# A change to a kernel

A Trainium2 kernel in raw Bass for eight cores. Each change is traced through the code before it is run; then its result is given, and at the end why.

## The inputs

The reference program's inputs, by name, type and shape, before any split over the cores:

~~~text
x: float32 [2, 1024, 256]
cond_1024: float32 [2, 256]
L0_cond_wi: float32 [256, 256]
L0_cond_ni: float32 [256]
L0_cond_wf: float32 [256, 256]
L0_cond_nf: float32 [256]
L0_cond_wg: float32 [256, 256]
L0_cond_ng: float32 [256]
L0_cond_wo: float32 [256, 256]
L0_cond_no_: float32 [256]
L0_cond_gn: float32 [256]
L0_cond_wm1: float32 [2048, 256]
L0_cond_nm1: float32 [256]
L0_cond_wm2: float32 [256, 1024]
L0_cond_nm2: float32 [1024]
L0_cond_wa0: float32 [256, 256]
L0_cond_na0: float32 [256]
L0_cond_wa1: float32 [1792, 256]
L0_cond_na1: float32 [256]
L0_cond_wa2: float32 [256, 896]
L0_cond_na2: float32 [896]
L0_cond_wa3: float32 [1536, 256]
L0_cond_ba3: float32 [1536]
L0_cond_na3: float32 [256]
L0_cond_wr: float32 [1536]
L0_cond_wa4: float32 [1536, 1536]
L0_cond_ba4: float32 [1536]
L0_cond_na4: float32 [1536]
L1_cond_Wqkv: float32 [256, 768]
L1_cond_bqkv: float32 [768]
L1_cond_Wproj: float32 [256, 256]
L1_cond_bproj: float32 [256]
L1_cond_W1: float32 [256, 1024]
L1_cond_b1: float32 [1024]
L1_cond_W2: float32 [1024, 256]
L1_cond_b2: float32 [256]
L1_cond_Wt: float32 [256, 1536]
L1_cond_bt: float32 [1536]
L1_cond_g1: float32 [256]
L1_cond_be1: float32 [256]
L1_cond_g2: float32 [256]
L1_cond_be2: float32 [256]
L2_cond_g1: float32 [256]
L2_cond_w_ada1: float32 [512, 256]
L2_cond_b_ada1: float32 [512]
L2_cond_w_qkv: float32 [768, 256]
L2_cond_b_qkv: float32 [768]
L2_cond_w_proj: float32 [256, 256]
L2_cond_b_proj: float32 [256]
L2_cond_g2: float32 [256]
L2_cond_w_ada2: float32 [512, 256]
L2_cond_b_ada2: float32 [512]
L2_cond_w_fc1: float32 [1024, 256]
L2_cond_b_fc1: float32 [1024]
L2_cond_w_fc2: float32 [256, 1024]
L2_cond_b_fc2: float32 [256]
L3_cond_norm1_w: float32 [256]
L3_cond_film1_w: float32 [256, 512]
L3_cond_film1_b: float32 [512]
L3_cond_q_w: float32 [256, 256]
L3_cond_q_b: float32 [256]
L3_cond_k_w: float32 [256, 256]
L3_cond_k_b: float32 [256]
L3_cond_v_w: float32 [256, 256]
L3_cond_v_b: float32 [256]
L3_cond_proj_w: float32 [256, 256]
L3_cond_proj_b: float32 [256]
L3_cond_norm2_w: float32 [256]
L3_cond_film2_w: float32 [256, 512]
L3_cond_film2_b: float32 [512]
L3_cond_mlp_w1: float32 [256, 1024]
L3_cond_mlp_b1: float32 [1024]
L3_cond_mlp_w2: float32 [1024, 256]
L3_cond_mlp_b2: float32 [256]
~~~

## The kernel

This version passes the check below. Parts that the changes do not touch are left out, as marked.

~~~python
from contextlib import ExitStack
import numpy as np
import concourse.bass as bass
from concourse import mybir
F32 = mybir.dt.float32
BF16 = mybir.dt.bfloat16
ACT = mybir.ActivationFunctionType
ALU = mybir.AluOpType
AX = mybir.AxisListType
NCORES, BATCHES = 8, 2
GROUP = NCORES // BATCHES
P = 128
B, L, D = 1, 1024, 256
# ... lines 14 to 17 left out
TB = L // P
# ... lines 19 to 23 left out
H, HD = 16, 16
HG = 4
NG = B * H // HG
OUT6 = 6 * D
ADA_H = 64 * ((int(D * 4.0 * 2 / 3) + 255) // 64)
BANK = 512
# ... lines 30 to 64 left out
STACKS = 3
# ... lines 66 to 73 left out
        self.sem, self.base = sem, 0
    def upto(self, n):
        return self.sem, self.base + n
class Counts:
# ... lines 78 to 84 left out
    def close(self, **reached):
        for n, k in reached.items():
            self._all[n].base += k
class Chain:
    def __init__(self, count):
        self.sem, self.n = count.sem, 0
# ... lines 91 to 110 left out
    def bf16(self, *shape):
        return self._take(shape, BF16)
# ... lines 113 to 126 left out
def condition(nc, m, S, io):
# ... lines 128 to 150 left out
    KO = OUT6 // P
    col, col_tmp, ada_cols, cst = a.f32(KO), a.f32(KO), a.f32(3, KO), a.f32(16)
# ... lines 153 to 181 left out
    def steps(tag, *names):
# ... lines 183 to 209 left out
    with nc.Block() as block:
# ... lines 211 to 274 left out
        def _(act):
# ... lines 276 to 279 left out
            def weight_scaling(i, known):
                w, t = part(SMALL[i])
                act.wait_ge(*scales.upto(known))
                nc.scalar.activation(w, w, ACT.Copy, scale=wscale[:, i:i + 1]).then_inc(scaled.sem, 1)
# ... lines 284 to 288 left out
            def big_scaling(i):
                act.wait_ge(*scales.upto(4))
                nc.scalar.activation(big[i], big[i], ACT.Copy, scale=wscale[:, 4:5]).then_inc(scaled.sem, 1)
# ... lines 292 to 295 left out
            def ints(tag):
                k = ADA_IN_OUT[tag][0]
                begin(act, tag, "ints")
                nc.scalar.activation(xT_u[:, 0:k // P, :], m.ps[:, TURN:TURN + k // P * B].rearrange("p (k b) -> p k b", b=B),
                                     ACT.Copy, bias=-MAGIC).then_inc(row_step.sem, 1)
# ... lines 301 to 320 left out
            nc.scalar.activation(m.cond_ints, m.ps[:, C_TURN:C_TURN + KD], ACT.Copy, bias=-MAGIC).then_inc(cols_ready.sem, 1)
# ... lines 322 to 339 left out
            for name in W0_SCALED:
                i = names0.index(name)
                raw = layer_w[i][0] if name != "up" else w_small[:, pool_part.stop:W0["up"][0] + W0["up"][1]]
                nc.scalar.activation(raw, raw, ACT.Copy, scale=w_scale[:, i:i + 1]).then_inc(w_scaled.sem, 1)
# ... lines 344 to 428 left out
        def _(dve):
# ... lines 430 to 455 left out
            def before_product(tag):
# ... lines 457 to 464 left out
                nc.vector.tensor_reduce(st[0:B, 3:4], x, AX.X, ALU.max, apply_absolute_value=True).then_inc(row_step.sem, 1)
# ... lines 466 to 484 left out
            def column_squares(tag):
                begin(dve, tag, "squares")
                link(nc.vector.tensor_tensor(col_tmp, col, col, ALU.mult))
                nc.vector.tensor_reduce(cst[:, 0:1], col_tmp, AX.X, ALU.add).then_inc(row_step.sem, 1)
# ... lines 489 to 610 left out
    S.close(rows_in=16, w_absum=len(absum_parts), w_sums_mm=1, w_scales=1, w_scaled=len(W0))
class LaterParams:
    PARTS = [("Wt", 0), ("Wt", 1), ("Wt", 2), ("film1", 0), ("film2", 0), ("ada1", 0), ("ada2", 0)]
    def __init__(self, nc, m, S, io, a):
# ... lines 615 to 618 left out
        two = lambda ap: ap.rearrange("b (i d) -> b i d", i=2)
# ... lines 620 to 700 left out
    def read_row(self, act, j, bank):
        name = self.PARTS[j][0]
        act.wait_ge(*self.mm.upto(j + 1))
        scale = self.small[0:B, 5 + int(name[-1]):6 + int(name[-1])] if name.startswith("ada") else 1.0
        for h, (to, plus) in enumerate(self.targets(j)):
# ... lines 706 to 734 left out
    def close(self, S):
        S.close(params_out=16)
# ... lines 737 to 760 left out
def hgrn_gates(nc, m, S, g, io):
# ... lines 762 to 773 left out
    FILLS = [("rows", n) for n in range(6)] + [("row", j) for j in range(BESIDE)] + [("sums", 0)]
# ... lines 775 to 778 left out
    def wait_free(eng, x):
        n = slot_of[x] - 2
        if n >= 0:
            what, j = FILLS[n]
            eng.wait_ge(*{"rows": ints_ready, "row": later.read, "sums": later.scales}[what].upto(j + 1))
    w3 = m.w[:, 0:3 * KD * D].rearrange("p (w k n) -> p w k n", w=3, k=KD)
    norm = [m.srow[:, w * D:(w + 1) * D] for w in range(3)]
    with nc.Block() as block:
# ... lines 787 to 863 left out
        def _(pe):
            def turn(c):
# ... lines 866 to 902 left out
        def _(act):
# ... lines 904 to 915 left out
            for c in range(CH):
                for w, func, out in ((0, ACT.Silu, g.i), (2, ACT.Silu, g.g), (1, ACT.Sigmoid, g.f)):
                    for t in range(CT):
                        act.wait_ge(*gates_mm.upto(CT * c + (t if w < 2 else t // 2 * 2 + 1) + 1))
                        at = t * BANK + w * D if w < 2 else CT * BANK + t * D
                        nc.scalar.activation(out[:, c * CT + t, :], m.ps[:, at:at + D], func,
                                             scale=dq[:, c, w, t:t + 1]).then_inc(gates_read.sem, 1)
# ... lines 923 to 927 left out
    S.close(var_ready=CH, rstd_ready=CH, quant_ready=3 * CH, turned=6 * CH, ints_ready=6 * CH, gates_mm=T,
            gates_read=3 * T, film_ready=CH, weighted=2 * CH)
    return later
def hgrn_scan(nc, m, S, g, later):
    chan_mm, chan_ready, scanned, back_mm, normed, var_ready, rstd_ready = S(
# ... lines 933 to 952 left out
    with nc.Block() as block:
# ... lines 954 to 957 left out
        def _(dve):
# ... lines 959 to 970 left out
            for c in range(CH):
# ... lines 972 to 992 left out
                last.then_inc(normed.sem, 1)
                dve.wait_ge(*normed.upto(c + 1))
# ... lines 995 to 1042 left out
        def _(pe):
# ... lines 1044 to 1053 left out
            def to_tokens(c):
                pe.wait_ge(*scanned.upto(KD * (c + 1)))
                if c:
                    pe.wait_ge(*normed.upto(c))
# ... lines 1058 to 1073 left out
        def _(act):
            def channels(c):
                if c >= 2:
                    act.wait_ge(*scanned.upto(KD * (c - 1)))
                for k in range(KD):
                    for j, dst in enumerate((fT, iT)):
                        act.wait_ge(*chan_mm.upto(4 * c + 2 * k + j + 1))
                        nc.scalar.activation(dst[:, c % 2, k, :], m.ps[:, j * BANK:(j + 1) * BANK],
                                             ACT.Copy).then_inc(chan_ready.sem, 1)
# ... lines 1083 to 1091 left out
    S.close(chan_mm=4 * CH, chan_ready=4 * CH, scanned=KD * CH, back_mm=CH, normed=CH, var_ready=2 * CH,
            rstd_ready=2 * CH, quant_ready=CH, turned=2 * CH, ints_ready=2 * CH, out_mm=T, out_ready=T - CT, added=CH - 1)
# ... lines 1094 to 1100 left out
        bank = (6 + k) * BANK
# ... lines 1102 to 1121 left out
def rows_read(nc, m, act, att, c, out_mm, out_ready, added, dq=None):
    if c >= 2:
        act.wait_ge(*added.upto(c - 1))
    for t in range(CT):
        act.wait_ge(*out_mm.upto(CT * c + t // 2 * 2 + 2))
        at = 2 * BANK + t * D
        scale = 1.0 if dq is None else dq[:, c % 2, t:t + 1]
        nc.scalar.activation(att[:, c % 2, t, :], m.ps[:, at:at + D], ACT.Copy, scale=scale).then_inc(out_ready.sem, 1)
# ... lines 1130 to 1156 left out
def ternary_mlp(nc, m, S, io, layer):
# ... lines 1158 to 1193 left out
    fills = {}
    def add_fill(x):
        fills[x] = 2 * len(fills)
# ... lines 1197 to 1211 left out
    with nc.Block() as block:
# ... lines 1213 to 1216 left out
        def _(dve):
# ... lines 1218 to 1232 left out
            def row_film(c):
# ... lines 1234 to 1239 left out
                scale, shift = m.param(b, scale_row), m.param(b, shift_row)
# ... lines 1241 to 1275 left out
            def hidden_row(i):
                c, t, p = i // CT, i % CT, i % 2
                scale = dq[:, c % 2, t:t + 1]
# ... lines 1279 to 1352 left out
        def _(pool):
# ... lines 1354 to 1372 left out
            def shift_rows(c):
                rows = u[:, c % 2, :, :]
                pool.wait_ge(*film_ready.upto(c))
                pool.tensor_tensor(rows, rows, over_tiles(m.param(c * CT // TB, shift_row)), ALU.add).then_inc(weighted.sem, 1)
# ... lines 1377 to 1417 left out
        def _(pe):
# ... lines 1419 to 1434 left out
            def up(i, part):
                c, t = i // CT, i % CT
                if t == 0 and part == 0:
                    pe.wait_ge(*ints_ready.upto(fills["rows", c] + KD))
# ... lines 1439 to 1449 left out
            def down(i):
                pe.wait_ge(*ints_ready.upto(fills["hidden", i] + 2))
# ... lines 1452 to 1472 left out
        def _(act):
            def read_bank(dst, n, done, upto):
                act.wait_ge(*done.upto(upto))
                bank = (4 + n % 2) * BANK
                nc.scalar.activation(dst, m.ps[:, bank:bank + BANK], ACT.Copy, bias=-MAGIC).then_inc(ints_ready.sem, 1)
# ... lines 1478 to 1495 left out
            def activate(i):
                c, t, p = i // CT, i % CT, i % 2
                if gated:
# ... lines 1499 to 1501 left out
                    nc.scalar.activation(pre[:, p, :], m.ps[:, 0:2 * BANK], ACT.Silu,
                                         scale=dq[:, c % 2, t:t + 1]).then_inc(gate_ready.sem, 1)
# ... lines 1504 to 1516 left out
            def read_out(i):
# ... lines 1518 to 1521 left out
                nc.scalar.activation(att[:, i % 4, :], m.ps[:, at:at + D], ACT.Copy, scale=hdq[:, i % SCALES, :]).then_inc(out_ready.sem, 1)
            def round_hidden(i):
                act.wait_ge(*hid_scale.upto(i + 1))
                nc.scalar.activation(hid_u[:, i % HIDDEN, :], hid_u[:, i % HIDDEN, :], ACT.Copy, bias=MAGIC,
                                     scale=hcq[:, i % 2, :]).then_inc(hid_quant.sem, 1)
            def high_weights():
                act.wait_ge(*raw_in.upto(16))
                nc.scalar.activation(qkv_high, qkv_raw, ACT.Copy).then_inc(w_high.sem, 1)
# ... lines 1530 to 1556 left out
    S.close(w_high=1, next_in_qkv=16, hid_scale=T, film_ready=CH - 1, row_ss=CT * n_norm, weighted=CH - 1, rstd2_ready=n_norm, var_ready=CH - 1, rstd_ready=CH - 1, quant_ready=CH - 1, turned=2 * CH,
            ints_ready=2 * CH + 2 * T, up_mm=n_up * T,
            gate_ready=T, hid_ready=T if gated else 0, hid_var=T if gated else 0, hid_rstd=T if gated else 0,
            hid_normed=T if gated else 0, hid_quant=T, hid_turned=2 * T, out_mm=T, out_ready=T, added=pool_rows, pre_ready=0 if gated else T,
            biased=0 if gated else CH)
# ... lines 1562 to 1568 left out
    S.close(stored=16)
def dense_rows(nc, m, dve, ch, c, p, hf, bn, mv, ve, rstd, var_ready, rstd_there, eps, scale, shift, centred, x=None):
# ... lines 1571 to 1609 left out
class FirstRows:
# ... lines 1611 to 1613 left out
        self.rows, self.dq = a.f32(1, CT, D), a.f32(2, CT)
# ... lines 1615 to 1676 left out
        link(nc.vector.tensor_reduce(am, self.weighted, AX.X, ALU.max, apply_absolute_value=True))
# ... lines 1678 to 1696 left out
    def close(self, S):
        S.close(**{f"{self.kind}_{n}": 1 for n in ("var", "rstd", "ready")})
        if self.layer == 0:
            S.close(**{f"{self.kind}_{n}": 1 for n in ("weighted", "rstd2", "quant")}, **{f"{self.kind}_squares": CT})
def high_part(nc, m, act, high, c, k, turned, high_ready, n=CW):
    act.wait_ge(*turned.upto(2 * c + k + 1))
    nc.scalar.activation(high[:, c % 2, k, 0:n], m.ps[:, (6 + k) * BANK:(6 + k) * BANK + n], ACT.Copy).then_inc(high_ready.sem, 1)
# ... lines 1704 to 1710 left out
        mm = nc.tensor.matmul(out, lhs, rhs, start=(j == 0), stop=(j == n - 1))
# ... lines 1712 to 1724 left out
def attention_rows(nc, m, S, io, layer):
# ... lines 1726 to 1755 left out
    with nc.Block() as block:
        @block.sync
        def _(sp):
# ... lines 1759 to 1769 left out
            sp.wait_ge(*stacks.preset.upto(2))
# ... lines 1771 to 1856 left out
        def _(act):
            def turned_rows(c):
# ... lines 1859 to 1864 left out
                for k in range(KD):
                    act.wait_ge(*turned.upto(2 * c + k + 1))
                    nc.scalar.activation(high[:, c % 2, k, :], m.ps[:, (6 + k) * BANK:(7 + k) * BANK], ACT.Copy,
                                         bias=-MAGIC).then_inc(high_ready.sem, 1)
            def scale_rows(c):
# ... lines 1870 to 1872 left out
                nc.scalar.activation(dq_row[:, c % 2, :], m.ps[:, 6 * BANK:7 * BANK], ACT.Copy).then_inc(dq_ready.sem, 1)
# ... lines 1874 to 1878 left out
            for c in range(CH):
                p = c % 2
                for n, i in enumerate(QK_ORDER):
# ... lines 1882 to 1893 left out
        def _(pe):
            def turn(c):
# ... lines 1896 to 1907 left out
            def qk_products(c):
                p = c % 2
                pe.wait_ge(*(low_ready if dense else high_ready).upto(2 * (c + 1)))
                for n, i in enumerate(QK_ORDER):
# ... lines 1912 to 1919 left out
                    if n == (1 if dense else 3) and c + 1 < CH:
                        turn(c + 1)
# ... lines 1922 to 1935 left out
            turn(0)
# ... lines 1937 to 1942 left out
    first.close(S)
    S.close(var_ready=CH - 1, rstd_ready=CH - 1, film_ready=CH - 1, turned=2 * CH, high_ready=2 * CH, low_ready=2 * CH if dense else 0, qk_mm=4 * CH,
            qk_high=4 * CH, qk_low=4 * CH, v_mm=2 * CH, v_ready=T, dq_mm=0 if dense else CH, dq_ready=0 if dense else CH,
            scaled=0 if dense else 4 * CH, qk_out0=32 * CH, qk_out1=32 * CH, cols_in=16 if layer == 1 else 0,
            rows_in=ROW_LOADS, film_in=16 * B)
SHIFT = 3 * HD
HALF_ROWS = P // 2
LOADS = 12
TWO_ONES = float(np.array([0x3F803F80], np.uint32).view(np.float32)[0])
AHEAD = TB // CT * (B - 1)
SLOTS = 3
HALF = L // 2
# ... lines 1955 to 1961 stand in the diff
FOLDED = FOLD_BATCHES[-1].stop
FIRST_UNITS = 2 * (HG * TQ - FOLDED)
EARLY_UNITS = FIRST_UNITS + 5
WARM_TURN, WARM_UNIT, WARM_KEYS, WARM_END = 44, 2, 12, 10
CATCH_UP, AHEAD_UNITS = 5, 12
FOLDS = 5
FIRST_FILLS = ("unit", "pair", "unit", "pair", "unit", "unit", "pair", "unit", "pair", "unit", "pair", "unit", "pair", "unit", "unit", "pair",
               "unit", "pair", "unit", "pair", "unit", "pair")
FIRST_MAXIMA = ("unit",) * 7 + (0, "unit", 0, "unit", 0, "unit", 0, "unit", 0, 1, "unit", 1, 2, 1, 2, 1, 2, 1, 2, 2)
def place(h):
    i = h // 2
    return i // (H // HG), i % (H // HG), h % 2
class Stacks:
    def __init__(self, m, S, io):
        a = Arena(m.arena)
        a.at = 2 * T * D
        self.q, self.k = a.bf16(STACKS, HG // 2, L), a.bf16(STACKS, HG // 2, L)
        self.key_words = m.arena[:, 2 * T * D + STACK_WORDS // 2:2 * T * D + STACK_WORDS]
        self.arrived = S(*(f"stack_in{i}" for i in range(STACKS)))
        self.preset, self.first_in = S("preset", "first_in")
        self.io = io
    def load(self, sp, i):
        b, hg, _ = place(2 * i)
        cols = slice(b * L, (b + 1) * L)
        self._queries(sp, i % STACKS, hg, slice(0, L), cols, self.arrived[i % STACKS])
        self._keys(sp, i % STACKS, hg, slice(0, L), cols, self.arrived[i % STACKS])
# ... lines 1988 to 1993 left out
    def _rows(self, half, blk, hg, odd, cols):
        rows = self.io["qk"][half, blk + hg // 2, 64 * (hg % 2):64 * (hg % 2) + 64, cols]
        return rows.rearrange("(j two p) n -> two p j n", two=2, p=HD)[odd]
    def _queries(self, sp, s, hg, to, cols, arrived):
        for odd in range(2):
            for r, half in enumerate((0, 0, 1)):
                at = HALF_ROWS * odd + r * HD
                sp.dma_start(self.q[at:at + HD, s, :, to], self._rows(half, 0, hg, odd, cols)).then_inc(arrived.sem, 16)
    def _keys(self, sp, s, hg, to, cols, arrived):
        for odd in range(2):
            for r, half in enumerate((0, 1, 0)):
                at = HALF_ROWS * odd + r * HD
                sp.dma_start(self.k[at:at + HD, s, :, to], self._rows(half, 2, hg, odd, cols)).then_inc(arrived.sem, 16)
    def clear(self, pool):
        for odd in range(2):
            pool.memset(self.key_words[HALF_ROWS * odd + 32:HALF_ROWS * (odd + 1), :], TWO_ONES).then_inc(self.preset.sem, 1)
# ... lines 2010 to 2017 stand in the diff
    high_pieces = [(name, WL[name][0] + at, BANK) for name in LATER for at in range(0, WL[name][1], BANK)] if layer == 1 else []
    later_in = dict(zip(LATER, S(*(f"next_in_{n}" for n in LATER))))
    stacks = Stacks(m, S, io)
    stack_in, q_st, k_st = stacks.arrived, stacks.q, stacks.k
    a = Arena(m.arena)
    v = a.f32(T, D)
    o_rows = a.f32(T, D)
    a.at += STACK_WORDS
    v_st = a.f32(2, TB, HG, 32)
# ... lines 2027 to 2032 stand in the diff
    rec = a.f32(2, TQ, HG)
    assert a.at <= RAW_AT + WL["proj"][0]
    m.o = o_rows
# ... lines 2036 to 2058 stand in the diff
                fills[step].append(("turn", NH - 1))
        done = max(done, upto)
        if step % TB == OUT_STEP and step > TB:
# ... lines 2062 to 2067 stand in the diff
    slot_of = {x: n for n, x in enumerate(ring)}
    def rows_of(h):
        return 16 * (HG * (h // 2) + 2 if h % 2 == 0 else HG * (h // 2 + 1))
    def loaded(s, n):
        return 16 * (LOADS * n - (0 if s else LOADS // 2))
    def shift_row(j):
        return slice(HALF_ROWS * (j % 2) + SHIFT, HALF_ROWS * (j % 2) + SHIFT + 1)
    RING = (0, 1, 7)
    PV_BANK = 6 * BANK
    def ring_bank(x):
        return RING[slot_of[x] % len(RING)] * BANK
    with nc.Block() as block:
        @block.sync
        def _(sp):
            def load_maxima(h):
                s, q = h // 2 % STACKS, h % 2
                sp.wait_ge(*max_read.upto(h + 1))
                if h == 0:
                    for odd in range(2):
                        sp.dma_start(q_st[shift_row(odd), 0, :, 0:HALF], first_max_t[odd:HG:2, :]).then_inc(row_in[0].sem, 16)
                for j in range(HG if h else 0):
                    sp.dma_start(q_st[shift_row(j), s, j // 2, q * HALF:(q + 1) * HALF],
                                 max_t[j * TQ:(j + 1) * TQ, q, :]).then_inc(row_in[q].sem, 16)
            stacks.load_first_queries(sp, 1)
            stacks.load(sp, 1)
            for h in range(NH):
                load_maxima(h)
                i = h // 2 + 2
                if h % 2 == 0 and i < NG:
# ... lines 2097 to 2103 stand in the diff
            pool.memset(v_st, 0.0).then_inc(ones_set.sem, 1)
            pool.wait_ge(*ones_set.upto(1))
            pool.memset(v_st[:, :, :, :, HD:HD + 1], 1.0).then_inc(ones_set.sem, 1)
            pool.wait_ge(*ones_set.upto(2))
            for i in range(NG):
                if i == 2:
                    add_output_bias(pool, m, layer)
                if i == 3:
                    if layer == 1:
# ... lines 2113 to 2115 left out
                if i >= 2:
                    pool.wait_ge(*pv_mm.upto(2 * TB * (i - 1)))
                for t in range(TB):
                    ins = pool.tensor_copy(v_st[:, i % 2, t, :, 0:HD],
                                           v[:, b * TB + t, hg * HG * HD:(hg + 1) * HG * HD].rearrange("p (j d) -> p j d", j=HG))
                    if t < TB - 1:
                        m.pool_chain.mark(ins)
                ins.then_inc(v_copied.sem, 1)
        @block.tensor
        def _(pe):
            def fill(x):
                n, bank = slot_of[x], ring_bank(x)
                if n >= len(RING):
                    what, j = ring[n - len(RING)]
                    pe.wait_ge(*{"unit": maxed, "turn": max_read, "out": normed}[what].upto(j + 1))
                if x[0] == "out":
                    turn_outputs(x[1], bank)
                    return
                if x[0] == "turn":
                    pe.wait_ge(*neg_ready.upto(x[1] + 1))
                    if x[1] == 0:
                        for t in range(TQ):
                            mm = nc.tensor.transpose(m.ps[0:HG, bank + t * P:bank + (t + 1) * P], neg[:, 0, t::TQ], m.ident[:, :])
                        mm.then_inc(max_turned.sem, 1)
                        return
# ... lines 2141 to 2152 stand in the diff
                return nc.tensor.matmul(m.ps[:, bank:bank + BANK], q_st[rows, s, j // 2, q * P:(q + 1) * P],
                                        k_st[rows, s, j // 2, half * BANK:(half + 1) * BANK], start=True, stop=True)
            def folded_pair(col):
                if col >= 2:
                    pe.wait_ge(*pair_read.upto(col - 1))
                for half in range(2):
                    mm = row_scores(0, col, half, (2 + 2 * (col % 2) + half) * BANK)
                mm.then_inc(pair_mm.sem, 1)
            def key_scores(step, r):
                h, t = step // TB, step % TB
# ... lines 2163 to 2176 stand in the diff
                    if h % 2 == 0:
# ... lines 2178 to 2184 stand in the diff
                mm.then_inc(pv_mm.sem, 1)
            def turn_outputs(h, bank):
                pe.wait_ge(*ot_ready.upto(h + 1))
                for t in range(TQ):
                    at = bank + t * P
                    mm = nc.tensor.transpose(m.ps[:, at:at + P], o_t[:, h % 2, t * P:(t + 1) * P], m.ident[:, :])
                mm.then_inc(o_turned.sem, 1)
            pe.wait_ge(*stacks.first_in.upto(16 * 3 * LOADS // 2))
            tiles, col = list(early), 0
            for what in FIRST_FILLS:
                if what == "pair":
                    folded_pair(col)
                    col += 1
                else:
                    fill(tiles.pop(0))
            for x in tiles:
                if x[0] == "turn":
# ... lines 2202 to 2205 left out
            pe.wait_ge(*pair_read.upto(FOLDED))
            for step in range(steps):
                tiles = fills_of(step)
                for what in STEP_ORDER:
                    if what == "tile":
                        if tiles:
                            fill(tiles.pop(0))
                    elif what == "values":
                        if step:
# ... lines 2215 to 2220 stand in the diff
            keep_warm(nc, m, 2, WARM_END)
            fill(("out", NH - 1))
        @block.vector
        def _(dve):
            def tile_max(x):
                if x[0] != "unit":
                    return
                u = x[1]
                h, col, half = unit_at(u)
                bank = ring_bank(x)
                dve.wait_ge(*s_mm.upto(u + 1))
                nc.vector.tensor_reduce(maxes[:, h % 2, col, half:half + 1], m.ps[:, bank:bank + BANK], AX.X, ALU.max).then_inc(maxed.sem, 1)
                if u == units - 1:
                    negate(h)
                elif h >= 2 and u == last_of(h - 1):
                    negate(h - 1)
            def fold(batch, n):
                cols = FOLD_BATCHES[batch]
                if n == 0:
                    dve.wait_ge(*pair_read.upto(cols.stop))
                else:
                    dve.wait_ge(*folded[batch].upto(n))
                rows, width = copied[:, cols.start:cols.stop, :], L >> n + 1
                if n == FOLDS - 1:
                    nc.vector.tensor_reduce(maxes[:, 0, cols.start:cols.stop, :], rows[:, :, 0:2 * width].rearrange("p c (s n) -> p c s n", s=2),
                                            AX.X, ALU.max).then_inc(folded[batch].sem, 1)
# ... lines 2247 to 2254 stand in the diff
                if h >= 2:
                    dve.wait_ge(*max_turned.upto(h - 1))
                nc.vector.tensor_reduce(neg[:, h % 2, :], maxes[:, h % 2, :, :], AX.X, ALU.max, negate=True).then_inc(neg_ready.sem, 1)
            def normalize(h):
                b, hg, q = place(h)
                dve.wait_ge(*o_turned.upto(h + 1))
                bank = ring_bank(("out", h))
                src = m.ps[:, bank:bank + BANK].rearrange("p (t j d) -> p t j d", t=TQ, j=HG)
                ch.link(dve, nc.vector.reciprocal(rec[:, q, :, :], src[:, :, :, HD]))
                tile = b * TB + q * TQ
                dst = o_rows[:, tile:tile + TQ, hg * HG * HD:(hg + 1) * HG * HD].rearrange("p t (j d) -> p t j d", j=HG)
                nc.vector.tensor_tensor(dst, src[:, :, :, 0:HD], rec[:, q, :, :].unsqueeze(3).to_broadcast([P, TQ, HG, HD]),
                                        ALU.mult).then_inc(normed.sem, 1)
            tiles, folds = list(early), [0] * len(FOLD_BATCHES)
            for what in FIRST_MAXIMA:
                if what == "unit":
                    tile_max(tiles.pop(0))
                else:
                    fold(what, folds[what])
                    folds[what] += 1
            negate(0)
            for x in tiles:
                tile_max(x)
# ... lines 2278 to 2285 stand in the diff
                    for c in range(AHEAD):
                        ch.mark(quantize_outputs(nc, m, dve, c))
            normalize(NH - 1)
        @block.scalar
# ... lines 2290 to 2300 stand in the diff
                    act.wait_ge(*o_turned.upto(h - 1))
                nc.scalar.activation(o_t[:, h % 2, :], m.ps[:, PV_BANK:PV_BANK + HALF], ACT.Copy).then_inc(ot_ready.sem, 1)
            def read_maxima(h):
                act.wait_ge(*max_turned.upto(h + 1))
                if h >= 2:
                    act.wait_ge(*row_in[h % 2].upto(rows_of(h - 2)))
                bank = ring_bank(("turn", h))
                if h == 0:
                    nc.scalar.activation(first_max_t[0:HG, :], m.ps[0:HG, bank:bank + HALF], ACT.Copy).then_inc(max_read.sem, 1)
                    return
                nc.scalar.activation(max_t[0:HG * TQ, h % 2, :], m.ps[0:HG * TQ, bank:bank + P], ACT.Copy).then_inc(max_read.sem, 1)
            def high_piece(i):
                name, at, n = high_pieces[i]
                act.wait_ge(*later_in[name].upto(16))
                nc.scalar.activation(m.w[:, at:at + n], raw_weights(m)[:, at:at + n], ACT.Copy).then_inc(w_high.sem, 1)
            for col in range(FOLDED):
                if col == FOLDED // 2 - 1:
                    act.wait_ge(*qk_out1.upto(0))
                act.wait_ge(*pair_mm.upto(col + 1))
                bank = (2 + 2 * (col % 2)) * BANK
                nc.scalar.activation(copied[:, col, :], m.ps[:, bank:bank + L], ACT.Copy).then_inc(pair_read.sem, 1)
            for x in early:
                if x[0] == "turn":
# ... lines 2324 to 2329 stand in the diff
                if step % TB == 0 and step:
                    read_outputs(step // TB - 1)
                if 0 <= step - TB < len(high_pieces):
# ... lines 2333 to 2340 stand in the diff
def quantize_outputs(nc, m, dve, c):
    mark, link = m.dve_chain.mark, lambda i: m.dve_chain.link(dve, i)
    o, u = m.o[:, c * CT:(c + 1) * CT, :], m.v[:, c * CT:(c + 1) * CT, :]
    am, scale, dq = (m.out_scales[:, i, c, :] for i in range(3))
    link(nc.vector.tensor_reduce(am, o, AX.X, ALU.max, apply_absolute_value=True))
    mark(nc.vector.tensor_scalar(dq, am, 1e-5, m.wmean[:, 1:2], ALU.max, ALU.mult))
    link(nc.vector.tensor_scalar(am, am, 1e-5, 1.0 / 127, ALU.max, ALU.mult))
    link(nc.vector.reciprocal(scale, am))
    for t in range(CT):
        last = nc.vector.tensor_scalar(u[:, t, :], o[:, t, :], scale[:, t:t + 1], MAGIC, ALU.mult, ALU.add)
# ... lines 2351 to 2353 left out
def projection(nc, m, S, layer):
# ... lines 2355 to 2366 left out
    with nc.Block() as block:
        @block.vector
        def _(dve):
# ... lines 2370 to 2378 left out
            def pair_of(c, half):
                t = c * CT + 2 * half
                at = out_bank(c, 2 * half)
                return slice(t, t + 2), m.ps[:, at:at + 2 * D].rearrange("p (t d) -> p t d", t=2)
            def products(c):
                for half in range(CT // 2):
                    tiles, out = pair_of(c, half)
                    dve.wait_ge(*out_mm.upto(CT * c + 2 * half + 2))
                    if dense:
                        nc.vector.tensor_tensor(product[:, tiles, :], out, over_tiles(m.param(0, 2), 2), ALU.mult).then_inc(scaled_out.sem, 1)
                    else:
                        for t in range(2):
                            x = m.X[:, tiles.start + t, :]
                            ch.mark(nc.vector.scalar_tensor_tensor(x, out[:, t, :], m.out_scales[:, 2, c, 2 * half + t:2 * half + t + 1], x,
                                                                   ALU.mult, ALU.add))
            def sums(c):
                for half in range(CT // 2):
                    tiles, _ = pair_of(c, half)
                    dve.wait_ge(*scaled_out.upto(CT // 2 * c + half + 1))
# ... lines 2398 to 2416 left out
        def _(act):
# ... lines 2418 to 2425 left out
            for t in range(0 if dense else CT, 0 if dense else T):
                act.wait_ge(*out_mm.upto(t // 2 * 2 + 2))
                at = out_bank(t // CT, t % CT)
                done = nc.scalar.activation(product[:, t, :], m.ps[:, at:at + D], ACT.Copy,
                                            scale=m.out_scales[:, 2, t // CT, t % CT:t % CT + 1])
# ... lines 2431 to 2433 left out
        def _(pe):
            def turn(c):
# ... lines 2436 to 2446 left out
            if dense:
                turn(0)
            for c in range(CH):
                if not dense:
                    keep_warm(nc, m, 0, 10 if c else 30)
                    turn(c)
# ... lines 2453 to 2464 left out
    S.close(turned=2 * CH, high_ready=2 * CH, low_ready=2 * CH if dense else 0, quant_ready=0 if dense else CH - AHEAD, out_mm=T, scaled_out=(T if dense else T - CT) // 2)
def dense_mlp(nc, m, S, io, layer):
# ... lines 2467 to 2485 left out
        eps, rows, gate, bias = 1e-5, (4, 5), 6, lambda b: m.param(b, 7)
    else:
        at = VECS["L3_mlp_b2"][0] - VECS[LAYER_ROWS[3][0]][0]
        eps, rows, gate, bias = 1e-6, (2, 3), None, lambda b: m.srow[:, at:at + D]
# ... lines 2490 to 2497 left out
    with nc.Block() as block:
# ... lines 2499 to 2569 left out
        def _(pool):
# ... lines 2571 to 2578 left out
            for c in range(CH + 1):
                if 1 <= c < CH:
                    row_roots(pool, m, c, ve, rstd, var_ready.upto(c), rstd_ready)
                if c:
# ... lines 2583 to 2585 left out
                    pool.tensor_tensor(x, x, over_tiles(bias((c - 1) * CT // TB)), ALU.add).then_inc(biased.sem, 1)
# ... lines 2587 to 2593 left out
        def _(pe):
            def turn(c):
# ... lines 2596 to 2628 left out
        def _(act):
# ... lines 2630 to 2649 left out
            def weight_scaling(which):
                act.wait_ge(*w_scales.upto(1))
                for i in which:
                    nc.scalar.activation(raw_parts[i], raw_parts[i], ACT.Copy, scale=wscale[:, i:i + 1]).then_inc(w_scaled.sem, 1)
# ... lines 2654 to 2663 left out
    S.close(var_ready=CH - 1, rstd_ready=CH - 1, film_ready=CH - 1, turned=2 * CH, high_ready=2 * CH, low_ready=2 * CH, up_mm=KH * CH,
            gelu_ready=KH * CH, hid_high=KH * CH, hid_low=KH * CH, out_mm=T, out_ready=T - CT, gated=CT, biased=CH)
    if prepares:
        S.close(w_absum=n_w, w_sums_mm=1, w_scales=1, w_scaled=n_w, **{f"next_in_{n}": 16 for n in WL})
def wide_rows(nc, m, S, io):
# ... lines 2669 to 2696 left out
    def width(c):
# ... lines 2698 to 2702 left out
    with nc.Block() as block:
# ... lines 2704 to 2771 left out
        def _(act):
            def weight_high(name):
                act.wait_ge(*raw_in[name].upto(16))
                nc.scalar.activation(part(name), raw_part(name), ACT.Copy).then_inc(w_high.sem, 1)
# ... lines 2776 to 2793 left out
        def _(pe):
            def turn(c):
# ... lines 2796 to 2827 left out
    S.close(var_ready=CH, rstd_ready=CH, film_ready=CH, turned=KD * n, high_ready=KD * n, low_ready=KD * n, qk_mm=KD * n,
            qk_high=KD * n, qk_low=KD * n, v_mm=2 * CH, v_ready=CT // 2 * CH, v_halved=CH - 1, rows_in=ROW_LOADS, film_in=16 * B, w_high=len(LATER),
            **{f"next_in_{n}": 16 for n in LATER})
def wide_attention(nc, m, S, layer):
    scores_mm, neg_ready, exped, p_turned, p_high, p_low, pv_mm, normed = S(
# ... lines 2833 to 2842 left out
    scale = D ** -0.5
    ch = m.dve_chain
    PAIRS = ((0, 0), (0, 1), (1, 0))
    with nc.Block() as block:
# ... lines 2847 to 2855 left out
        def _(pe):
            def scores(g):
                if g >= 2:
                    pe.wait_ge(*exped.upto(g - 1))
# ... lines 2860 to 2865 left out
            def turn(g):
                pe.wait_ge(*exped.upto(g + 1))
# ... lines 2868 to 2873 left out
            def values(g):
# ... lines 2875 to 2877 left out
                if g >= 2:
                    pe.wait_ge(*normed.upto(g - 1))
                at = (6 + g % 2) * BANK
                pairs = [((high, low)[i][:, g % 2, t, :], m.v_halves[l][:, t, :]) for t in range(TB) for i, l in PAIRS]
                split_products(nc, m.ps[:, at:at + D], pairs).then_inc(pv_mm.sem, 1)
# ... lines 2883 to 2892 left out
        def _(dve):
            def row_max(g):
                dve.wait_ge(*scores_mm.upto(g + 1))
                if g >= 2:
                    dve.wait_ge(*exped.upto(g - 1))
                ch.link(dve, nc.vector.tensor_reduce(neg[:, g % 2, :], m.ps[:, 2 * (g % 2) * BANK:2 * (g % 2 + 1) * BANK], AX.X, ALU.max,
                                                     negate=True))
                nc.vector.tensor_scalar(neg[:, g % 2, :], neg[:, g % 2, :], scale, None, ALU.mult).then_inc(neg_ready.sem, 1)
# ... lines 2901 to 2904 left out
            def normalize(g):
                ch.link(dve, nc.vector.reciprocal(rec[:, g % 2, :], total[:, g % 4, :]))
                dve.wait_ge(*pv_mm.upto(g + 1))
                at = (6 + g % 2) * BANK
                nc.vector.tensor_scalar(m.o[:, g, :], m.ps[:, at:at + D], rec[:, g % 2, :], None, ALU.mult).then_inc(normed.sem, 1)
# ... lines 2910 to 2918 left out
        def _(act):
            def exp(g):
                act.wait_ge(*neg_ready.upto(g + 1))
                if g >= 2:
                    act.wait_ge(*p_turned.upto(g - 1))
                if g >= 4:
                    act.wait_ge(*normed.upto(g - 3))
                nc.scalar.activation(prob[:, g % 2, :], m.ps[:, 2 * (g % 2) * BANK:2 * (g % 2 + 1) * BANK], ACT.Exp, scale=scale,
                                     bias=neg[:, g % 2, :], accum_out=total[:, g % 4, :]).then_inc(exped.sem, 1)
            def high_of(g):
                act.wait_ge(*p_turned.upto(g + 1))
                if g >= 2:
                    act.wait_ge(*pv_mm.upto(g - 1))
                nc.scalar.activation(high[:, g % 2, :, :].rearrange("p t n -> p (t n)"), m.ps[:, 4 * BANK:6 * BANK],
                                     ACT.Copy).then_inc(p_high.sem, 1)
# ... lines 2934 to 2938 left out
    S.close(scores_mm=OT, neg_ready=OT, exped=OT, p_turned=OT, p_high=OT, p_low=OT, pv_mm=OT, normed=OT, v_halved=2)
# ... lines 2940 to 2975 left out
    S.close(turned=KD, high_ready=KD, low_ready=KD, out_mm=1)
# ... lines 2977 to 2995 left out
        bank = j % UP_BANKS * BANK
# ... lines 2997 to 3051 left out
    S.close(turned=KD, high_ready=KD, low_ready=KD, up_mm=KH, gelu_ready=KH, hid_high=KH, hid_low=KH, out_mm=OT, biased=1)
# ... lines 3053 to 3057 left out
        m.X = sb("X", [P, T, D])
# ... lines 3059 to 3077 left out
        m.arena = sb("arena", [P, ARENA])
        m.ps = ctx.enter_context(nc.psum_tensor("ps", [P, 8 * BANK], F32))
        m.param = lambda b, i: m.prow[:, (b * PMAX + i) * D:(b * PMAX + i + 1) * D]
        S = Counts(nc, ctx)
# ... lines 3082 to 3153 left out
~~~

## The check

Each version is built for the chip and then run in the instruction-level simulator with its race detector on. The run must end, and the outputs must be finite and agree with the reference within bounds. A version can fail by a data race, a semaphore race, a deadlock, NaN or inf, wrong values, a read of memory that it has not written, or a refusal by the build. The simulator fills memory that was never written with NaN and refuses most reads of bytes that still belong to an earlier tile.

## Change 1, to the kernel above

~~~diff
--- before.py
+++ after.py
@@ -1955,7 +1955,8 @@
 NH = 2 * NG
 TQ = HALF // P
 UNITS = HG * TQ * 2
-STEP_UNITS = UNITS // TB
+COPIED = (13, 14, 15)
+HALF_UNITS = UNITS - 2 * len(COPIED)
 STEP_ORDER = (("keys", 0), "tile", ("keys", 1), "tile", "values", "tile", "tile")
 OUT_STEP = 2
 FOLD_BATCHES = (range(0, 4), range(4, 8), range(8, 10))
@@ -2010,8 +2011,8 @@
 def attention(nc, m, S, io, layer):
     s_mm, maxed, neg_ready, max_turned, max_read = S("s_mm", "maxed", "neg_ready", "max_turned", "max_read")
     row_in = S(*(f"row_in{i}" for i in range(2)))
-    st_mm, exped, pv_mm, ot_ready, o_turned, normed, v_copied, ones_set = S(
-        "st_mm", "exped", "pv_mm", "ot_ready", "o_turned", "normed", "v_copied", "ones_set")
+    slot_mm, slot_read, late_folded, pv_mm, ot_ready, o_turned, normed, v_copied, ones_set = S(
+        "slot_mm", "slot_read", "late_folded", "pv_mm", "ot_ready", "o_turned", "normed", "v_copied", "ones_set")
     w_high, = S("w_high")
     pair_mm, pair_read, qk_out1 = S("pair_mm", "pair_read", "qk_out1")
     folded = S(*(f"folded{i}" for i in range(len(FOLD_BATCHES))))
@@ -2027,6 +2028,7 @@
     prob_at = a.at
     prob = a.f32(SLOTS, HG, HALF)
     copied = m.arena[:, prob_at:prob_at + FOLDED * L // 2].bitcast(BF16).rearrange("p (c n) -> p c n", c=FOLDED)
+    later_copied = a.bf16(2, len(COPIED), L)
     o_t = a.f32(2, HALF)
     maxes, neg = a.f32(2, UNITS // 2, 2), a.f32(2, UNITS // 2)
     max_t, first_max_t = a.bf16(2, P), a.bf16(HALF)
@@ -2036,23 +2038,25 @@
     scale = HD ** -0.5
     ch = m.dve_chain
     steps = NH * TB
-    units = FIRST_UNITS + (NH - 1) * UNITS
+    units = FIRST_UNITS + (NH - 1) * HALF_UNITS
+    pairs_of = [(2 * jj * TQ + q, (2 * jj + 1) * TQ + q) for jj in range(HG // 2) for q in range(TQ)]
+    order = [(col, half) for two in pairs_of for half in range(2) for col in two if col not in COPIED]
     def unit_at(u):
         if u < FIRST_UNITS:
             return 0, FOLDED + u // 2, u % 2
-        h, n = divmod(u - FIRST_UNITS, UNITS)
-        return h + 1, n // 2, n % 2
+        h, n = divmod(u - FIRST_UNITS, HALF_UNITS)
+        return (h + 1, *order[n])
     def last_of(h):
-        return FIRST_UNITS + h * UNITS
+        return FIRST_UNITS + h * HALF_UNITS
     fills = {step: [] for step in range(-1, steps)}
     done = 0
     for step in fills:
         upto = EARLY_UNITS + int(CATCH_UP * (step + 1))
         if step >= 0:
-            upto = min(upto, FIRST_UNITS + STEP_UNITS * (step + 1) + AHEAD_UNITS, units)
+            upto = min(upto, FIRST_UNITS + HALF_UNITS * (step + 1) // TB + AHEAD_UNITS, units)
         for u in range(done, upto):
             fills[step].append(("unit", u))
-            h, n = divmod(u - FIRST_UNITS, UNITS)
+            h, n = divmod(u - FIRST_UNITS, HALF_UNITS)
             if u >= FIRST_UNITS and n == 1:
                 fills[step].append(("turn", h))
             if u == units - 1:
@@ -2062,6 +2066,21 @@
             fills[step].append(("out", step // TB - 1))
     assert done == units
     early = list(fills[-1])
+    first_step = [0] + [max(0, next(step for step in fills if ("unit", last_of(h - 1)) in fills[step])) for h in range(1, NH)]
+    end_step = first_step[1:] + [next(step for step in fills if ("turn", NH - 1) in fills[step])]
+    copies, fold_of = {}, {}
+    for h in range(1, NH):
+        apart = (end_step[h] - first_step[h]) // (len(COPIED) + 1)
+        copies.update({first_step[h] + apart * i: (h, i) for i in range(len(COPIED))})
+        fold_of[end_step[h] - 1] = h
+        assert apart and first_step[h] + apart * len(COPIED) < end_step[h]
+    assert len(copies) == (NH - 1) * len(COPIED)
+    slots = []
+    for step in range(steps):
+        slots += [("exp", step, 0), ("exp", step, 1)] + ([("copy", *copies[step])] if step in copies else [])
+    number = {x: n for n, x in enumerate(slots)}
+    def slot_bank(x):
+        return (2 + 2 * (number[x] % 2)) * BANK
     def fills_of(step):
         return list(fills[step])
     ring = [x for step in range(-1, steps) for x in fills_of(step)] + [("out", NH - 1)]
@@ -2097,7 +2116,7 @@
                     if h == 0:
                         sp.wait_ge(*qk_out1.upto(0))
                     if i >= STACKS:
-                        sp.wait_ge(*st_mm.upto(4 * TB * (i - STACKS + 1)))
+                        sp.wait_ge(*slot_mm.upto(number["exp", 2 * TB * (i - STACKS + 1) - 1, 1] + 1))
                     stacks.load(sp, i)
         @block.gpsimd
         def _(pool):
@@ -2141,12 +2160,15 @@
                     nc.tensor.transpose(m.ps[0:HG * TQ, bank:bank + P], neg[:, x[1] % 2, :], m.ident[:, :]).then_inc(max_turned.sem, 1)
                     return
                 h, col, half = unit_at(x[1])
+                if h and x[1] == last_of(h - 1):
+                    stack_there(h)
+                row_scores(h, col, half, bank).then_inc(s_mm.sem, 1)
+            def stack_there(h):
                 i = h // 2
-                if h == 1 and x[1] == last_of(0):
+                if h == 1:
                     pe.wait_ge(*stack_in[0].upto(16 * LOADS // 2))
-                if h and h % 2 == 0 and x[1] == last_of(h - 1):
+                elif h % 2 == 0:
                     pe.wait_ge(*stack_in[i % STACKS].upto(loaded(i % STACKS, i // STACKS + 1)))
-                row_scores(h, col, half, bank).then_inc(s_mm.sem, 1)
             def row_scores(h, col, half, bank):
                 s, j, q = h // 2 % STACKS, col // TQ, TQ * (h % 2) + col % TQ
                 rows = slice(HALF_ROWS * (j % 2), HALF_ROWS * (j % 2) + SHIFT)
@@ -2163,14 +2185,23 @@
                 s, q = h // 2 % STACKS, h % 2
                 if t == 0 and r == 0:
                     pe.wait_ge(*row_in[q].upto(rows_of(h)))
-                if step:
-                    pe.wait_ge(*exped.upto(2 * (step - 1) + r + 1))
+                slot = number["exp", step, r]
+                if slot >= 2:
+                    pe.wait_ge(*slot_read.upto(slot - 1))
                 for j in (2 * r, 2 * r + 1):
-                    bank = (2 + j) * BANK
+                    bank = slot_bank(("exp", step, r)) + j % 2 * BANK
                     rows = slice(HALF_ROWS * (j % 2), HALF_ROWS * (j % 2) + SHIFT + 1)
                     mm = nc.tensor.matmul(m.ps[:, bank:bank + BANK], k_st[rows, s, r, t * P:(t + 1) * P],
                                           q_st[rows, s, r, q * HALF:(q + 1) * HALF], start=True, stop=True)
-                mm.then_inc(st_mm.sem, 1)
+                mm.then_inc(slot_mm.sem, 1)
+            def copied_scores(step):
+                h, i = copies[step]
+                slot = number["copy", h, i]
+                stack_there(h)
+                pe.wait_ge(*slot_read.upto(slot - 1))
+                for half in range(2):
+                    mm = row_scores(h, COPIED[i], half, slot_bank(("copy", h, i)) + half * BANK)
+                mm.then_inc(slot_mm.sem, 1)
             def values(step):
                 h, t = step // TB, step % TB
                 if t == 0:
@@ -2178,7 +2209,7 @@
                         pe.wait_ge(*v_copied.upto(h // 2 + 1))
                     if h:
                         pe.wait_ge(*ot_ready.upto(h))
-                pe.wait_ge(*exped.upto(2 * step + 2))
+                pe.wait_ge(*slot_read.upto(number["exp", step, 1] + 1))
                 for j in range(HG):
                     mm = nc.tensor.matmul(m.ps[32 * j:32 * j + 32, PV_BANK:PV_BANK + HALF], v_st[:, h // 2 % 2, t, j, :],
                                           prob[:, step % SLOTS, j, :], start=(t == 0), stop=(t == TB - 1))
@@ -2215,6 +2246,8 @@
                             values(step - 1)
                     else:
                         key_scores(step, what[1])
+                        if what[1] and step in copies:
+                            copied_scores(step)
                 for x in tiles:
                     fill(x)
             values(steps - 1)
@@ -2247,8 +2280,23 @@
                 else:
                     nc.vector.tensor_tensor(rows[:, :, 0:width], rows[:, :, 0:width], rows[:, :, width:2 * width],
                                             ALU.max).then_inc(folded[batch].sem, 1)
+            def late_fold(h, n):
+                if n == 0:
+                    dve.wait_ge(*slot_read.upto(number["copy", h, len(COPIED) - 1] + 1))
+                else:
+                    dve.wait_ge(*late_folded.upto(FOLDS * (h - 1) + n))
+                rows, width = later_copied[:, h % 2], L >> n + 1
+                if n == FOLDS - 1:
+                    out = maxes[:, h % 2, COPIED[0]:COPIED[-1] + 1, :]
+                    nc.vector.tensor_reduce(out, rows[:, :, 0:2 * width].rearrange("p c (s n) -> p c s n", s=2), AX.X,
+                                            ALU.max).then_inc(late_folded.sem, 1)
+                else:
+                    nc.vector.tensor_tensor(rows[:, :, 0:width], rows[:, :, 0:width], rows[:, :, width:2 * width],
+                                            ALU.max).then_inc(late_folded.sem, 1)
             def negate(h):
                 dve.wait_ge(*maxed.upto(last_of(h)))
+                if h:
+                    dve.wait_ge(*late_folded.upto(FOLDS * h))
                 if h == 0:
                     for batch in folded:
                         dve.wait_ge(*batch.upto(FOLDS))
@@ -2278,8 +2326,13 @@
             for step in range(steps):
                 if step % TB == OUT_STEP + 1 and step > TB:
                     normalize(step // TB - 1)
+                upcoming = list(range(FOLDS)) if step in fold_of else []
                 for x in fills_of(step):
                     tile_max(x)
+                    if upcoming:
+                        late_fold(fold_of[step], upcoming.pop(0))
+                for n in upcoming:
+                    late_fold(fold_of[step], n)
                 if AHEAD and layer == 2 and step == steps - TB + OUT_STEP + 2:
                     dve.wait_ge(*normed.upto(NH // B))
                     dve.wait_ge(*v_copied.upto(NG // B))
@@ -2290,11 +2343,19 @@
         def _(act):
             def exps(step):
                 for r in range(2):
-                    act.wait_ge(*st_mm.upto(2 * step + r + 1))
+                    slot = ("exp", step, r)
+                    act.wait_ge(*slot_mm.upto(number[slot] + 1))
                     if step >= SLOTS and r == 0:
                         act.wait_ge(*pv_mm.upto(step - SLOTS + 1))
                     nc.scalar.activation(prob[:, step % SLOTS, 2 * r:2 * r + 2, :].rearrange("p j n -> p (j n)"),
-                                         m.ps[:, (2 + 2 * r) * BANK:(4 + 2 * r) * BANK], ACT.Exp, scale=scale).then_inc(exped.sem, 1)
+                                         m.ps[:, slot_bank(slot):slot_bank(slot) + L], ACT.Exp, scale=scale).then_inc(slot_read.sem, 1)
+            def copy_scores(step):
+                h, i = copies[step]
+                slot = ("copy", h, i)
+                act.wait_ge(*slot_mm.upto(number[slot] + 1))
+                if h >= 3 and i == 0:
+                    act.wait_ge(*late_folded.upto(FOLDS * (h - 2)))
+                nc.scalar.activation(later_copied[:, h % 2, i, :], m.ps[:, slot_bank(slot):slot_bank(slot) + L], ACT.Copy).then_inc(slot_read.sem, 1)
             def read_outputs(h):
                 act.wait_ge(*pv_mm.upto(TB * (h + 1)))
                 if h >= 2:
@@ -2324,6 +2385,8 @@
                     read_maxima(x[1])
             for step in range(steps):
                 exps(step)
+                if step in copies:
+                    copy_scores(step)
                 for x in fills_of(step):
                     if x[0] == "turn":
                         read_maxima(x[1])
@@ -2333,8 +2396,8 @@
                     high_piece(step - TB)
             read_outputs(NH - 1)
     loads = [len([i for i in range(NG) if i % STACKS == s]) for s in range(STACKS)]
-    S.close(s_mm=units, maxed=units, pair_mm=FOLDED, pair_read=FOLDED, **{f"folded{i}": FOLDS for i in range(len(FOLD_BATCHES))}, neg_ready=NH, max_turned=NH, max_read=NH, st_mm=2 * steps,
-            exped=2 * steps, pv_mm=steps, ot_ready=NH, o_turned=NH, normed=NH, v_copied=NG, preset=2, ones_set=2,
+    S.close(s_mm=units, maxed=units, pair_mm=FOLDED, pair_read=FOLDED, **{f"folded{i}": FOLDS for i in range(len(FOLD_BATCHES))}, neg_ready=NH, max_turned=NH, max_read=NH, slot_mm=len(slots),
+            slot_read=len(slots), late_folded=FOLDS * (NH - 1), pv_mm=steps, ot_ready=NH, o_turned=NH, normed=NH, v_copied=NG, preset=2, ones_set=2,
             row_in0=rows_of(NH - 2), row_in1=rows_of(NH - 1), w_high=len(high_pieces),
             **{f"next_in_{n}": 16 for n in LATER if layer == 1},
             first_in=16 * 3 * LOADS // 2, **{f"stack_in{s}": loaded(s, n) for s, n in enumerate(loads)})
~~~

### Trace

1. The diff, hunk by hunk.
   - Constants: `STEP_UNITS` goes; `COPIED = (13, 14, 15)` and `HALF_UNITS = 26` come (`UNITS` = 4·4·2 = 32).
   - Semaphores: `st_mm` and `exped` become `slot_mm` and `slot_read`; `late_folded` is new.
   - Arena: `later_copied`, bf16 (2, 3, 1024), after `prob`; `o_t`, `maxes`, `neg`, `max_t` and `rec` move up.
   - Schedule: new `units`, `order`, `first_step`, `end_step`, `copies`, `fold_of`, `slots`, `slot_bank` (banks 2-3 and 4-5 alternating).
   - Sync: the stack reload waits on `slot_mm`.
   - PE: `stack_there`, slotted `key_scores`, `copied_scores`, new wait in `values`.
   - DVE: `late_fold`, an extra wait in `negate`, folds interleaved with tiles.
   - ACT: slotted `exps`, new `copy_scores`. `S.close` follows.

2. Numbers. B=1 gives NG=4, NH=8, TB=8, steps=64, TQ=4. FOLDED=10, FIRST_UNITS=12, EARLY_UNITS=17, and `units` = 12+7·26 = 194. `pairs_of` is (0,4)…(3,7),(8,12),(9,13),(10,14),(11,15). The filter leaves 16+4+6 = 26 entries covering columns 0 to 12 in both halves, so `order[n]` is never out of range.

3. Fills. Step -1 takes units 0..16. Later bounds are 22, 27, 32, 37, then 24 + 26(step+1)//8: 40 at step 4, 193 at step 51, 194 at step 52. `assert done == units` holds. FIRST_FILLS holds 12 units and 10 pairs and FIRST_MAXIMA 12 units and 5 folds per batch, matching FIRST_UNITS and FOLDED.

4. Copies. First units of heads 1..7 are 12, 38, 64, 90, 116, 142, 168, in steps -1 (clamped to 0), 4, 12, 20, 28, 36, 44. `end_step` for heads 1..7 is 4, 12, …, 44, 52. Head 1: `apart` 1, copies at 0, 1, 2, fold at 3; the assertion reads 0+3 < 4. Head 2: copies 4, 6, 8, fold 11. Head 7: copies 44, 46, 48, fold 51. There are 21 copies on distinct steps and 149 slots, so both assertions hold.

5. Can a slot's banks be overwritten while ACT reads them? Slot n shares banks with n-2, and `pe.wait_ge(*slot_read.upto(slot - 1))` requires n-1 reads, hence slots 0..n-2. ACT reads exp 0, exp 1, copy in numbering order, and its queue is FIFO. PE issues keys 0, keys 1, then `copied_scores`, the same order; the Trainium skill's tensor engine page says matmuls start and complete in program order, so `slot_mm` counts match. At step 8, copy is n+2 and waits for exp(8,0); exp(9,1)=n+4 waits for the copy. Slots 0 and 1 have no wait, but `pe.wait_ge(*pair_read.upto(FOLDED))` precedes the loop and frees banks 2 to 5.

6. Do two row tiles meet in one bank? `key_scores` puts even j in the first bank and odd j in the second. Both copied matmuls use j=3, one bank each. The ring keeps 0, 1, 7 behind `maxed`, `max_read` and `normed`, so reordered columns of different row tiles that reuse a bank are ordered by those waits.

7. Is head h's stack present when `copied_scores` reads it? At step 4 this may precede the fill of unit 38, but it calls `stack_there(h)` itself: stack 1 at 192. Head 6 at step 36 needs stack 0 at 16·(24-6)=288, loaded after `number["exp", 15, 1] + 1`. That point follows all key scores of heads 0 and 1, head 1's copies at steps 0..2, and head 1's units, finished by step 4. Odd heads from 3 share a stack already waited for.

8. `later_copied` reuse. Head 3's first copy (step 12) waits for 5 late folds, done in step 3; head 7's (step 44) waits for 25, done in step 35. `late_fold(h, 0)` waits for the third copy's read. Each fold waits for `FOLDS*(h-1)+n` before reading the preceding write.

9. Fold arithmetic: widths 512, 256, 128, 64, then 64 elements reduced as (2, 32) into `maxes[:, h%2, 13:16, :]`, shape [P,3,2]. Are any `maxes` entries stale at `negate(h)`? For heads 1 to 7, columns 0..12 are covered by `maxed.upto(last_of(h))`, 13..15 by `late_folded.upto(FOLDS * h)`. Folding reduces bf16 copies for what is only a softmax shift, later stored in bf16 `max_t` anyway, and the same shift enters every key score. Values stay safe.

10. Can DVE deadlock? `negate(1)` fires at unit 38 in step 4, after fold step 3; `negate(7)` fires at unit 193 in step 52, after fold step 51. In step 3, `late_fold(1,0)` waits for ACT's step-2 copy, which needs PE's step-2 work, whose ring waits need tiles already reduced. At step 11 there are four tiles, and `for n in upcoming` issues the fifth fold.

11. Can ACT deadlock? At step 8 it runs exps, copy, then `read_outputs(0)`, which needs values(7). PE reaches values(7) after `copied_scores`, which waits only for exp(8,0); that exponent needs `pv_mm` 6, already issued. Turn 1 in step 4 follows unit 39, and `neg_ready` comes from unit 38. Key scores of head 1 start at step 8 and of head 7 at step 56, after turns in steps 4 and 52. No cycle appears.

12. Could `exps` overwrite `copied`, which aliases `prob`? Step 0 scores need `row_in[0]`, which follows `negate(0)` and all three `folded` batches. `later_copied` lies past `prob`, and its first write comes after ACT's `qk_out1.upto(0)` wait.

13. Space. The addition is 2·3·1024 bf16 = 12 KiB per partition. RAW_AT, WL and ARENA are left out, so `assert a.at <= RAW_AT + WL["proj"][0]` cannot be totalled. `maxes` also moves by 3072 words and DVE writes it early; whether an outgoing DMA still reads the new place depends on left-out lines of `attention_rows`. Neither supports a printed fault.

14. Legality: the copy reads two whole PSUM banks on ACT and writes bf16 to SBUF; the folds use SBUF inputs starting at partition 0. `S.close` gives 149, 149 and 35, equal to the increments. The final `keep_warm` on bank 2 follows `values(63)`, which waits for slot 149.

15. Weighing: no printed fault remains. The riskiest new access is the copied scores sharing banks 2 to 5 with the exponents, closed by `slot_read.upto(slot - 1)`; the reuse of `later_copied` is closed by `late_folded.upto(FOLDS * (h - 2))`. What is left is the unseen arena layout, a build refusal if too full. The forecast is a pass.

Verdict before the run: it passes the check (chance of passing: 84 in 100).

### Result

The version passed the check. It also gave the right result on a Trainium2 chip.

## Why change 1 passed

A near version failed with a data race:

~~~text
RaceCondition: Single-core race (core 0)
READ(arena) without proper synchronization with prior op WRITE(arena) that updates stack_in1 to 160, but this READ only waited on stack_in1 >= 0. The prior op is SDMA packets on HWDGE queue of SP (qSPDynamicHW) engines 0,1,2,3,4,5,6,7,8,9,10,11,12,13,14,15 (#80 on engine 0).
Prior Instruction I-2408 :  SP DMACopy out=[dt.bfloat16@arena_set+4317184:[[67200, 16], [1024, 2], [1, 1024]]] in=[dt.bfloat16@qk_set+344064:[[1024, 16], [32768, 2], [1, 1024]]] queue=qSPDynamicHW mode=Copy oob_is_err=True cce_op=AluOpType.bypass single_packet=False ant_dge_precooked=True  update:S[stack_in1]+=16
[cut]
~~~

From that version to this one:

~~~diff
--- before.py
+++ after.py
@@ -2161,10 +2161,13 @@
                     return
                 h, col, half = unit_at(x[1])
+                if h and x[1] == last_of(h - 1):
+                    stack_there(h)
+                row_scores(h, col, half, bank).then_inc(s_mm.sem, 1)
+            def stack_there(h):
                 i = h // 2
-                if h == 1 and x[1] == last_of(0):
+                if h == 1:
                     pe.wait_ge(*stack_in[0].upto(16 * LOADS // 2))
-                if h and h % 2 == 0 and x[1] == last_of(h - 1):
+                elif h % 2 == 0:
                     pe.wait_ge(*stack_in[i % STACKS].upto(loaded(i % STACKS, i // STACKS + 1)))
-                row_scores(h, col, half, bank).then_inc(s_mm.sem, 1)
             def row_scores(h, col, half, bank):
                 s, j, q = h // 2 % STACKS, col // TQ, TQ * (h % 2) + col % TQ
@@ -2195,4 +2198,5 @@
                 h, i = copies[step]
                 slot = number["copy", h, i]
+                stack_there(h)
                 pe.wait_ge(*slot_read.upto(slot - 1))
                 for half in range(2):
~~~

The easiest break is `copied_scores` reading a stack whose load has not landed. It runs after `("keys", 1)`, so only one tile of the step precedes it. In step 4 that tile is unit 37, while head 2's first unit, 38, comes later. The old stack wait sat inside the fill of that unit, so head 2's first copy would run ahead of it.

`stack_there(h)` now sits at the head of `copied_scores`. For head 2 it waits for `loaded(1, 1)` = 16·12 = 192 on `stack_in1`, which is all twelve DMAs.

The near version lacked that call. Its message has an arena read that "only waited on stack_in1 >= 0" against the DMA that brings the count to 160. The reader is cut off, but the diff leaves the waits in `fill` the same in effect and adds one only to the copied matmuls; of those, only head 2's first copy, at step 4, reads stack 1 ahead of unit 38's wait. By the printed issue order, 160 is the tenth DMA, a key load to partition 64; column 13 has j = 3 and reads rows from 64. The code gives the same gap to head 4 at step 20 (unit 89 before 90) and head 6 at step 36 (unit 141 before 142); not run.

The rule comes from the Trainium skill's DMA page: DMA data counts as landed only once the full semaphore increment has arrived.

The trace in hindsight. The forecast was right, and step 7 decided it: the copy "may precede the fill of unit 38, but it calls `stack_there(h)` itself". The tile order makes that precedence certain.

Step 11 is false in "`copied_scores`, which waits only for exp(8,0)". At step 8 it also runs `stack_there(2)`, waiting for 192 on `stack_in1`. That wait was already met at step 4, so the no-deadlock conclusion stands.

Recounted and correct: 194 units, 21 copies, 149 slots, 35 late folds.

Step 13 left the arena total and earlier outgoing DMAs open; step 12 leaned partly on `qk_out1`, and step 14 on the unseen body of `keep_warm`. The pass settles the build's space check and, for this run, the detector's view of those accesses.

To carry over. When a change adds a second reader of a DMA-loaded buffer to a software-pipelined queue, find the first trip where it is issued ahead of the old reader that carried the load's wait, and check that it waits for the full count itself.
